# A change to a kernel

A Trainium2 kernel in raw Bass. Each change is traced through the code before it is run; then its result is given, and at the end why.

## The inputs

The reference program's inputs, by name, type and shape:

~~~text
L0_attn_x: float32 [2, 2048, 256]
L0_attn_Wq: float32 [256, 256]
L0_attn_bq: float32 [256]
L0_attn_Wk: float32 [256, 256]
L0_attn_bk: float32 [256]
L0_attn_Wv: float32 [256, 256]
L0_attn_bv: float32 [256]
L0_attn_Wo: float32 [256, 256]
L0_attn_bo: float32 [256]
L0_ffn_w1: float32 [8, 256, 128]
L0_ffn_b1: float32 [8, 128]
L0_ffn_w2: float32 [8, 128, 256]
L0_ffn_b2: float32 [8, 256]
L0_ffn_centroids: float32 [8, 256]
L0_ffn_w_route: float32 [8, 256]
L0_c: float32 [2, 256]
L0_wmod: float32 [256, 1536]
~~~

## The kernel

This version passes the check below. Parts that the changes do not touch are left out, as marked.

~~~python
import math
import concourse.bass as bass
from concourse import mybir
from contextlib import ExitStack
F32 = mybir.dt.float32
F32R = mybir.dt.float32r
ALU = mybir.AluOpType
ACT = mybir.ActivationFunctionType
AXX = mybir.AxisListType.X
P = 128
LN_EPS = 1e-5
DEN_EPS = 1e-6
# ... lines 13 to 17 left out
    def plus(self, d):
        k = self.h + d
        return Unit(self.it + k // 2 if k // 2 else self.it, k % 2, self.n_units, self.per_batch)
    def __bool__(self):
        return not isinstance(self.it, int) or 0 <= 2 * self.it + self.h < self.n_units
    def nth(self, i):
        return isinstance(self.it, int) and 2 * self.it + self.h == i
    def count(self, n=1, c=0):
        return self.it * (2 * n) + (self.h * n + c)
    def tile(self, t):
        return self.it * 4 + (2 * self.h + t)
    def batch(self):
        return self.it // (self.per_batch // 2)
def wait(eng, sem, value):
    if isinstance(value, int) and value <= 0:
# ... lines 33 to 39 stand in the diff
SINGLE_POWERS = 8
BO_STEPS = (6, 7, 8, 9, 10, 13, 14, 15)
def adaln_block(nc, x, wqkvT, rows, cols, woT, w1, w2, b2, cT, wmod, out):
    S, E = x.shape
    B = cT.shape[1]
    NE, _, HID = w1.shape
    NC = E // P
    NT = S // P
# ... lines 48 to 54 left out
    with ctx:
# ... lines 56 to 59 left out
        def sem(name):
            return ctx.enter_context(nc.semaphore(name))
        def unit(u):
            return Unit(u // 2, u % 2, NU, UPB)
# ... lines 64 to 71 left out
        x_sb = sb("x_sb", [P, NT, E])
        q_sb = sb("q_sb", [P, NT, E])
        ident = sb("ident", [P, P])
        ones_r = sb("ones_r", [P, P], F32R)
        ones_f = ones_r[:, :].bitcast(F32)
# ... lines 77 to 79 left out
        c_sb = sb("c_sb", [P, NC, B])
        c_exp = sb("c_exp", [P, NC, B])
        c_den = sb("c_den", [P, NC, B])
        c_rec = sb("c_rec", [P, NC, B])
        c_wide = sb("c_wide", [P, NC, 32])
        c_silu = c_wide[:, :, 0:B]
# ... lines 86 to 98 left out
        mod_col = sb("mod_col", [P, 4, B])
# ... lines 100 to 104 left out
        wqk_hi, wqk_lo = (setup_r[:, i * n_qk:(i + 1) * n_qk].rearrange("p (c n) -> p c n", c=NC) for i in range(2))
        wqk_raw = q_sb[:, 0:NC * 2, :].rearrange("p (c k) e -> p c (k e)", c=NC)
# ... lines 107 to 115 left out
        bqk_raw, bo_raw = setup_f[0:33, 0:2 * E], setup_f[0:B, 2 * E:3 * E]
        b2_raw = setup_f[0:NE, 3 * E:4 * E]
        mod_of = setup_f[:, 4 * E:5 * E]
        bqk_t = setup_r[0:33, 2 * n_qk:2 * n_qk + 2 * E]
# ... lines 120 to 122 left out
        bqk_r = sb("bqk_r", [P, 2 * E], F32R)
# ... lines 124 to 142 left out
        SLOTS = 4
        stats = sb("stats", [P, SLOTS + 2, 2, 6])
        mv = sb("mv", [P, SLOTS + 2, 2, 2])
        var_eps = sb("var_eps", [P, SLOTS + 2, 2])
        neg_mean = sb("neg_mean", [P, SLOTS + 2, 2])
        rstd = sb("rstd", [P, SLOTS + 2, 2])
        neg_mr = sb("neg_mr", [P, SLOTS + 2, 2])
        nat = sb("nat", [P, SLOTS, 2, E])
        nat_e = sb("nat_e", [P, 2, E])
        tr_f = sb("tr_f", [P, 2, NC, 2 * P])
        skip("ahead_of_tr", 192)
        tr_hi = sb("tr_hi", [P, 3, NC, 2 * P], F32R)
        tr_lo = sb("tr_lo", [P, 3, NC, 2 * P], F32R)
# ... lines 156 to 175 left out
        bank = [ctx.enter_context(nc.psum_tensor(f"bank{i}", [P, 512], F32)) for i in range(8)]
        chunks = "p (c n) -> p c n"
# ... lines 178 to 185 left out
        d_c = sem("d_c"); d_wmod = [sem(f"d_wmod{k}") for k in range(3)]; d_qk = [sem(f"d_qk{c}") for c in range(NC)]
        d_wo = sem("d_wo"); d_w = sem("d_w"); d_small = sem("d_small"); d_bias = sem("d_bias")
        x_in = [sem(f"x_in{h}") for h in range(2)]
        y_out = [sem(f"y_out{h}") for h in range(2)]
        const_step = sem("const_step"); const_ready = sem("const_ready")
        c_exp_ready = sem("c_exp_ready"); silu_step = sem("silu_step"); silu_ready = sem("silu_ready")
        modcol_done = sem("modcol_done"); modcol_ready = sem("modcol_ready")
        modrow_done = sem("modrow_done"); modrow_step = sem("modrow_step"); modrow_read = sem("modrow_read")
        bo_ready = sem("bo_ready"); bo_put = sem("bo_put"); bo_got = sem("bo_got"); mod_put = sem("mod_put"); mod_got = sem("mod_got")
        qk_step = sem("qk_step"); qk_ready = sem("qk_ready")
        zero_rows = sem("zero_rows"); wide_ready = sem("wide_ready"); d_wv = sem("d_wv"); zero_first = sem("zero_first"); warm_done = sem("warm_done"); ones_ready = sem("ones_ready")
        cent_done = sem("cent_done"); cent_n2_ready = sem("cent_n2_ready"); cent_ready = sem("cent_ready")
        cent_sq_ready = sem("cent_sq_ready"); route_step = sem("route_step"); route_ready = sem("route_ready")
        b2_split = sem("b2_split"); b2_ready = sem("b2_ready")
        w_hi_done = sem("w_hi_done"); w_hi_end = sem("w_hi_end"); w_ready = sem("w_ready")
# ... lines 201 to 206 stand in the diff
        f_ksum = sem("f_ksum"); f_ksrow = sem("f_ksrow"); f_step = sem("f_step"); f_kvm = sem("f_kvm")
        f_m = sem("f_m"); f_m_hi = sem("f_m_hi"); f_m_read = sem("f_m_read"); f_ready = sem("f_ready")
        o_prod = sem("o_prod"); o_den = sem("o_den"); o_z = sem("o_z"); o_qz = sem("o_qz"); o_tp = sem("o_tp")
        o_hi = sem("o_hi"); o_lo = sem("o_lo"); o_y = sem("o_y"); o_x1 = sem("o_x1")
        e_st = sem("e_st"); e_stats = sem("e_stats"); e_eps = sem("e_eps"); e_pow = sem("e_pow")
        e_rstd = sem("e_rstd"); e_xn = sem("e_xn"); e_xc = sem("e_xc")
        e_h = sem("e_h"); e_sq = sem("e_sq"); e_n2 = sem("e_n2"); e_rn = sem("e_rn")
        e_tp = sem("e_tp"); e_hi = sem("e_hi"); e_lo = sem("e_lo")
        e_route = sem("e_route"); e_lgn = sem("e_lgn"); e_gstep = sem("e_gstep"); e_cos = sem("e_cos"); e_logit = sem("e_logit"); e_gnat = sem("e_gnat")
        e_top = sem("e_top"); e_shift = sem("e_shift"); e_gexp = sem("e_gexp"); e_gT = sem("e_gT"); e_gThi = sem("e_gThi"); e_gThi2 = sem("e_gThi2"); e_gTr = sem("e_gTr")
        g_put = sem("g_put"); g_got = [sem(f"g_got{p}") for p in range(NP)]
        e_f1 = sem("e_f1"); e_gelu = sem("e_gelu"); e_mul = sem("e_mul")
        e_hhi = sem("e_hhi"); e_hlo = sem("e_hlo"); e_hlo_v = sem("e_hlo_v"); e_hlo_end = sem("e_hlo_end")
        e_f2 = sem("e_f2"); e_yg = sem("e_yg"); e_y = sem("e_y")
        last_f2 = sem("last_f2"); last_scaled = sem("last_scaled"); last_y = sem("last_y")
        met_v = sem("met_v"); met_g = sem("met_g"); met_s = sem("met_s")
# ... lines 223 to 246 left out
        def slot_of(u):
            return u.count() % SLOTS
        def rstd_call(u):
            return u if u < SINGLE_POWERS else SINGLE_POWERS + (u - SINGLE_POWERS) // 2
        def lo_calls(u, t=1):
            k = u.count()
            return 2 * k + t + 1 if k < IN_HALVES else IN_HALVES + k + 1
# ... lines 254 to 268 left out
        def _(sp):
            def load_x(it, h):
                t = it * 4 + 2 * h
                wait(sp, x_in[h], it * 16)
                sp.dma_start(x_sb[:, bass.ds(t, 2), :], x_tiles[:, bass.ds(t, 2), :]).then_inc(x_in[h], 16)
            x_tiles = x.rearrange("(t p) e -> p t e", p=P)
            out_tiles = out.rearrange("(t p) e -> p t e", p=P)
            def load_wmod(k):
                cols_k = slice(k * 2 * E, (k + 1) * 2 * E)
                sp.dma_start(wmod_sb[:, :, cols_k], wmod_chunks[:, :, cols_k]).then_inc(d_wmod[k], 16)
            load_x(0, 0)
# ... lines 280 to 286 stand in the diff
            load_x(1, 1)
            sp.dma_start(w1_raw[:, 0, :, :], w1[:, 0:P, :].rearrange("e p j -> p e j")).then_inc(d_w, 16)
            sp.dma_start(w1_raw[:, 1, :, :], w1[:, P:2 * P, :].rearrange("e p j -> p e j")).then_inc(d_w, 16)
            sp.dma_start(w2_raw, w2.rearrange("e p d -> p e d")).then_inc(d_w, 16)
            sp.dma_start(wo_sb[:, :, :], woT.rearrange("(c p) n -> p c n", p=P)).then_inc(d_wo, 16)
            for it in range(2, NU // 2):
                load_x(it, 0)
                load_x(it, 1)
# ... lines 295 to 299 left out
            for g, k in enumerate(MOD_ROWS):
# ... lines 301 to 304 left out
            def store(u):
                wait(sp, e_y, u.count(1, 1))
                sp.dma_start(out_tiles[:, bass.ds(u.tile(0), 2), :],
                             x_sb[:, bass.ds(u.tile(0), 2), :]).then_inc(y_out[u.h], 16)
# ... lines 309 to 328 left out
            for t in range(2):
                sp.wait_ge(last_y, t + 1)
                sp.dma_start(out_tiles[:, NT - 2 + t, :], x_sb[:, NT - 2 + t, :]).then_inc(y_out[1], 16)
# ... lines 332 to 334 left out
        def _(pool):
            gp = nc.gpsimd
            gp.memset(ident[:, :], 0.0).then_inc(const_step, 1)
            gp.memset(head_mask[:, :], 1.0).then_inc(const_step, 1)
            gp.memset(minus_half[:, :], -0.5)
            gp.memset(euler[:, :], math.e)
            pool.wait_ge(const_step, 2)
            gp.affine_select(out=ident[:, :], in_=ident[:, :], compare_op=ALU.not_equal, fill=1.0,
                             base=0, pattern=[[-1, P]], channel_multiplier=1).then_inc(const_step, 1)
            heads = head_mask[:, :].rearrange("p (h d) -> p h d", d=D)
            gp.affine_select(out=heads, in_=heads, compare_op=ALU.is_ge, fill=0.0,
                             base=0, pattern=[[-D, P // D], [0, D]], channel_multiplier=1).then_inc(const_step, 1)
            pool.wait_ge(const_step, 4)
            gp.affine_select(out=heads, in_=heads, compare_op=ALU.is_ge, fill=0.0,
# ... lines 349 to 359 stand in the diff
                gp.tensor_tensor(neg_mr[:, of, :], neg_mean[:, of, :], rstd[:, of, :], ALU.mult).then_inc(done, 1)
            def rstd_a(u, n=1):
                wait(pool, a_stats, u.count(1, n))
                wait(pool, a_xn, u.count(1, n - SLOTS))
                make_rstd(rstd_call(u.count()) + 1, slot_of(u), n, a_eps, a_pow, a_rstd)
            def split_lo(u):
# ... lines 366 to 368 left out
                else:
                    wait(pool, a_hi, u.count(1, 1))
                wait(pool, a_qk, u.count(2, -2))
                for t in range(2) if u.count() < IN_HALVES else (None,):
                    tok = slice(None) if t is None else slice(t * P, (t + 1) * P)
                    gp.tensor_tensor(tr_lo[:, h, :, tok], tr_f[:, h, :, tok], tr_hi[:, h, :, tok].bitcast(F32),
                                     ALU.subtract).then_inc(a_lo, 1)
            def split_weights_lo(i):
                pool.wait_ge(w_hi_end, i + 1)
                gp.tensor_tensor(weight_rows(i, 1), w_raw[:, i:i + 1, :], weight_rows(i, 0).bitcast(F32), ALU.subtract)\
                  .then_inc(w_ready, 1)
            def add_ksum(u):
# ... lines 381 to 383 left out
                gp.tensor_tensor(k_sum[:, b, :, :], k_sum[:, b, :, :], k_sb[:, u.h, :, :], ALU.add).then_inc(a_kst, 1)
            def add_bo(u):
                wait_alone(pool, met_g, a_xn, u.count(1, 1))
                xt = x_sb[:, bass.ds(u.tile(0), 2), :]
                gp.tensor_tensor(xt, xt, of_batch(mod_row[:, :, 4, :], u.batch()).to_broadcast([P, 2, E]), ALU.add)\
                  .then_inc(a_bo, 1)
            def step_a(u):
                if u.nth(UPB + 6):
                    rstd_e(unit(0))
                if any(u.nth(j) for j in range(SINGLE_POWERS - 2)):
                    rstd_a(u.plus(2))
# ... lines 395 to 398 left out
                if u.h and u.plus(3) and not any(u.nth(j) for j in range(SINGLE_POWERS - 3)):
                    rstd_a(u.plus(3), 2)
                if weights_ahead(u):
                    split_weights_lo(u.count(1, -2))
                if u.nth(UPB + 2):
                    pool.wait_ge(f_ksrow, 1)
                    gp.memset(prod[:, :, D:D + 1], DEN_EPS)
# ... lines 406 to 409 left out
                if u.nth(UPB + 4):
                    make_qz(unit(1))
                if any(u.nth(j) for j in range(UPB + 4, UPB + 7)):
                    make_prod(u.plus(-2 - UPB))
                if u.count() in BO_STEPS:
# ... lines 415 to 422 stand in the diff
                wait_alone(pool, met_g, o_z, u.count(1, 0))
                q4 = q_sb[:, bass.ds(u.tile(0), 2), :].rearrange("p t (h d) -> p t h d", d=D)
                ks = of_batch(ksum_row, u.batch()).rearrange("p o (h d) -> p o h d", d=D).to_broadcast([P, 2, NH, D])
                gp.tensor_tensor(prod[:, :, 0:D].rearrange("p (t h) d -> p t h d", t=2), q4, ks, ALU.mult)\
                  .then_inc(o_prod, 1)
            def make_qz(u):
# ... lines 429 to 433 left out
                gp.tensor_tensor(n4, q4, z4, ALU.mult).then_inc(o_qz, 1)
            def rstd_e(u):
                wait(pool, e_stats, u.count(1, 1))
                wait_alone(pool, met_g, e_xn, u.count(1, -1))
                make_rstd(u.count(1, 1), SLOTS + u.h, 1, e_eps, e_pow, e_rstd)
            def norm_e(u):
                wait(pool, e_lgn, u.count(1, -1))
                wait_alone(pool, met_g, e_sq, u.count(2, 2))
                gp.tensor_scalar(h_n2[:, u.h, :], h_n2[:, u.h, :], NORM_EPS2, None, ALU.max).then_inc(e_n2, 1)
                wait(pool, e_n2, u.count(1, 1))
                gp.tensor_tensor(h_rn[:, u.h, :], h_n2[:, u.h, :], minus_half[:, 0:2], ALU.pow)\
                  .then_inc(e_rn, 1)
            def lo_e(u, p):
# ... lines 447 to 450 left out
                gp.tensor_tensor(hid_lo[:, p, :, :], hid_g[:, p % 2, :, :], hid_hi[:, p, :, :].bitcast(F32),
                                 ALU.subtract).then_inc(e_hlo, 1)
            def exp_gates(u):
                wait(pool, e_top, u.count(1, 1))
                gp.tensor_tensor(second_by[:, :], top[:, :, 1], top[:, :, 0], ALU.subtract).then_inc(e_shift, 1)
                wait(pool, e_shift, u.count(1, 1))
                gp.tensor_tensor(g_second[:, :], euler[:, :], second_by[:, :], ALU.pow).then_inc(e_gexp, 1)
            def add_experts(u):
                wait_alone(pool, met_g, e_yg, u.count(1, 1))
                xt = x_sb[:, bass.ds(u.tile(0), 2), :]
                gp.tensor_tensor(xt, xt, y_g[:, :, :], ALU.add).then_inc(e_y, 1)
            def lo_gates(u):
# ... lines 463 to 471 left out
                gp.tensor_tensor(gT_r[32:32 + NE, u.h, :], gT_f[0:NE, u.h, :], gT_r[0:NE, u.h, :].bitcast(F32),
                                 ALU.subtract).then_inc(e_gTr, 1)
# ... lines 474 to 503 left out
            def normalise_centroids():
                pool.wait_ge(cent_n2_ready, 1)
                gp.tensor_tensor(cent_rn[:, :], cent_n2[:, :], minus_half[:, :], ALU.pow).then_inc(cent_ready, 1)
            step_a(u0)
# ... lines 508 to 511 left out
            norm_e(u0)
            make_qz(unit(2))
            add_ksum(unit(NU - 1))
            pipeline(gp, step_e, -1, 6, NU - 6)
        @block.scalar
        def _(act):
            ac = nc.scalar
            act.dma_start(c_sb[:, :, :], cT.rearrange("(c p) b -> p c b", p=P)).then_inc(d_c, 16)
            act.dma_start(bqk_raw[0:1, :], rows[:, 0:2 * E]).then_inc(d_bias, 16)
            act.dma_start(bqk_raw[32:33, :], rows[:, 0:2 * E]).then_inc(d_bias, 16)
            act.wait_ge(d_c, 16)
            ac.activation(c_exp[:, :, :], c_sb[:, :, :], ACT.Exp, scale=-1.0).then_inc(c_exp_ready, 1)
            small = [(bo_raw, rows[0, 2 * E:3 * E].partition_broadcast(B)), (cols_sb[:, :], cols), (b2_raw, b2[0:NE, :])]
# ... lines 525 to 530 stand in the diff
                wait(act, a_kv, u.count(1, 1 - SLOTS))
                for t in range(2):
                    last = ac.activation(nat[:, i, t, :], x_sb[:, u.tile(t), :], ACT.Identity,
                                         bias=neg_mr[:, i, t:t + 1], scale=rstd[:, i, t:t + 1])
                last.then_inc(a_xn, 1)
            def modulate(u, b):
                wait(act, a_tp, u.count(1, 1))
                if u.plus(-2):
                    wait(act, a_lo, lo_calls(u.plus(-2)))
                tp = bank[5][:, :].rearrange(chunks, c=NC)
                for c in range(NC):
                    last = ac.activation(tr_f[:, u.h, c, :], tp[:, c, :], ACT.Identity,
                                         bias=of_batch(mod_col[:, c, :], b), scale=of_batch(mod_col[:, 2 + c, :], b))
                last.then_inc(a_hf, 1)
            def cast_activations(u):
                wait(act, a_hf, u.count(1, 1))
                wait(act, a_qk, u.count(2, -2))
                ac.activation(tr_hi[:, u.h, :, :], tr_f[:, u.h, :, :], ACT.Copy).then_inc(a_hi_end, 1)
            def cast_weights(i):
                act.wait_ge(d_w, 48)
                ac.activation(weight_rows(i, 0), w_raw[:, i:i + 1, :], ACT.Copy).then_inc(w_hi_end, 1)
            def negative_part(u, t):
                wait(act, a_qk, u.count(2, t + 1))
                ac.activation(e_sb[:, t, :], bank[2 + t][:, :], ACT.Relu, scale=-1.0).then_inc(a_neg, 1)
            def exp_qk(u, t):
                wait(act, a_neg, u.count(2, t + 1))
                ac.activation(e_sb[:, t, :], e_sb[:, t, :], ACT.Exp, scale=-1.0).then_inc(a_exp, 1)
            def keep_ksum_kv():
                act.wait_ge(f_ksum, B)
                act.wait_ge(f_kvt, NC * B)
                ac.activation(ksum_row[:, 1, :], bank[6][:, 0:E], ACT.Copy)
                ac.activation(kv_b[:, :, :].rearrange("p c n -> p (c n)"), bank[6][:, E:2 * E], ACT.Copy).then_inc(f_ksrow, 1)
            def scale_xk(b):
                act.wait_ge(a_kv, UPB * (b + 1))
                wait(act, f_kvm, b)
                for c in range(NC):
                    last = ac.activation(xk_sb[:, c, :, 0:P],
                                         xk_bank(b)[:, c * E:(c + 1) * E].rearrange("p (k n) -> p k n", k=NC), ACT.Identity,
                                         scale=mod_col[:, 2 + c, b:b + 1])
                last.then_inc(f_acc, 1)
            def hi_m(b, product):
                act.wait_ge(f_m_read, b + 1)
                ac.activation(m_hi[:, b, :, :].rearrange("p c n -> p (c n)"), product[:, :], ACT.Copy).then_inc(f_m_hi, 1)
            def hi_o(u):
                wait(act, o_tp, u.count(1, 1))
                wait(act, o_y, u.count(1, 0))
                ac.activation(qz_hi[:, :, :].rearrange("p c n -> p (c n)"), bank[0][:, :], ACT.Copy).then_inc(o_hi, 1)
            def normalise_e(u):
# ... lines 579 to 584 left out
                for t in range(2):
                    last = ac.activation(xn[:, t, :], x_sb[:, u.tile(t), :], ACT.Identity,
                                         bias=neg_mr[:, SLOTS + u.h, t:t + 1], scale=rstd[:, SLOTS + u.h, t:t + 1])
                last.then_inc(e_xn, 1)
            def hi_e(u):
# ... lines 590 to 593 left out
                ac.activation(tr_hi[:, place_e(u), :, :].rearrange("p c n -> p (c n)"), norm_bank(u)[:, :], ACT.Copy)\
                  .then_inc(e_hi, 1)
            def square(u):
                wait(act, e_h, u.count(1, 1))
                wait(act, e_rn, u.count(1, -1))
                for t in range(2):
                    ac.activation(xn[:, t, :], nat_e[:, t, :], ACT.Square,
                                  accum_out=h_n2[:, u.h, t:t + 1]).then_inc(e_sq, 1)
            def step_a(u):
# ... lines 603 to 607 left out
                if u.plus(1):
                    modulate(u.plus(1), u.plus(1).batch())
# ... lines 610 to 622 left out
                    normalise(u.plus(2))
                if u.nth(UPB + 4):
                    hi_o(unit(0))
                if u.plus(1) and weights_late(u.plus(1)):
                    cast_weights(u.count(1, 1))
                if weights_ahead(u.plus(1)):
# ... lines 629 to 640 stand in the diff
                    act.wait_ge(d_small, 16 * N_SMALL)
                    ac.activation(b2_t, b2_raw, ACT.Copy).then_inc(b2_split, 1)
                    act.wait_ge(warm_done, 1)
                else:
                    rows = slice(32 * (part - 1), 32 * (part - 1) + NE)
                    ac.activation(b2_r[rows, :], b2_raw, ACT.Copy).then_inc(b2_ready, 1)
            def keep_gates(u):
                wait(act, e_gT, u.count(1, 1))
                wait(act, e_f2, u.count(NP, 1 - 2 * NP))
                ac.activation(gT_r[0:NE, u.h, :], gT_f[0:NE, u.h, :], ACT.Copy).then_inc(e_gThi, 1)
                ac.activation(gT_r[64:64 + NE, u.h, :], gT_f[0:NE, u.h, :], ACT.Copy).then_inc(e_gThi2, 1)
            def gelu(u, p):
                wait(act, e_f1, u.count(NP, p + 1))
                for j in range(2):
                    e = 2 * p + j
                    half = bank[2 + p][:, 2 * P * j:2 * P * (j + 1)]
                    last = ac.activation(half, half, ACT.Gelu, bias=b1_sb[:, e:e + 1])
                last.then_inc(e_gelu, 1)
            def hi_hid(u, p):
                wait(act, e_mul, u.count(NP, p + 1))
                wait(act, e_f2, u.count(NP, p + 1 - NP))
                ac.activation(hid_hi[:, p, :, :].rearrange("p j n -> p (j n)"), gated(p), ACT.Copy).then_inc(e_hhi, 1)
# ... lines 663 to 708 left out
            pipeline(ac, step_e, -1, 6, NU - 4)
        @block.tensor
        def _(pe):
            te = nc.tensor
            def mm3(out_ap, l_hi, l_lo, r_hi, r_lo, start, stop, shared=False):
                te.matmul(out_ap, l_hi, r_hi, start=start, stop=False, skip_group_check=shared)
                te.matmul(out_ap, l_hi, r_lo, start=False, stop=False, skip_group_check=shared)
                return te.matmul(out_ap, l_lo, r_hi, start=False, stop=stop, skip_group_check=shared)
            def transposes(of, to):
                dst = to[:, :].rearrange(chunks, c=NC)
                for c in range(NC):
                    for t in range(2):
# ... lines 721 to 741 stand in the diff
                wait(pe, a_fm, u.count(2, 2))
                for t in range(2):
                    for c in range(NC):
                        last = te.matmul(xk_bank(b)[:, c * E:(c + 1) * E], nat[:, slot_of(u), t, c * P:(c + 1) * P],
                                         k_sb[:, u.h, t, :], start=(first_of_batch and t == 0 and c == 0),
                                         stop=(last_of_batch and t == 1), skip_group_check=True)
                last.then_inc(a_kv, 1)
            def kv_of(b, c):
# ... lines 750 to 752 left out
                for k in range(NC):
                    last = te.matmul(kvt(b, c), wv_sb[:, k, c * P:(c + 1) * P], xk_sb[:, k, c, 0:P if b else P + B],
                                     start=(k == 0), stop=(k == NC - 1))
                last.then_inc(f_kvt, 1)
            def step_a(u):
# ... lines 758 to 761 left out
                if u.plus(1):
                    tp_a(u.plus(1))
# ... lines 764 to 779 left out
            u0 = unit(0)
            pe.wait_ge(zero_first, 1)
            for _ in range(WARM[0]):
                te.matmul(bank[3][:, 0:E], b2_r[:, 0:P], b2_r[:, :], start=True, stop=True)
            pe.wait_ge(d_wmod[0], 16)
            pe.wait_ge(silu_ready, 1)
            for k in range(4):
                for c in range(NC):
                    last = te.matmul(bank[0][:, k * B:(k + 1) * B], wmod_sb[:, c, k * P:(k + 1) * P],
# ... lines 789 to 795 stand in the diff
            def mod_rows():
                pe.wait_ge(d_wmod[1], 16)
                pe.wait_ge(d_wmod[2], 16)
                pe.wait_ge(wide_ready, 1)
                for c in range(NC):
                    for g, k in enumerate(MOD_ROWS):
# ... lines 802 to 808 stand in the diff
                pe.wait_ge(cent_sq_ready, 1)
                pe.wait_ge(modcol_ready, 1)
                for c in range(NC):
                    last = te.matmul(bank[0][:, 0:NE], ones_f, cent_sq[:, c, :], start=(c == 0), stop=(c == NC - 1))
                last.then_inc(cent_done, 1)
            step_a(unit(1))
            def sum_k(b, to):
                pe.wait_ge(a_kst, UPB * (b + 1) + 1)
                pe.wait_ge(cent_n2_ready, 1)
                for t in range(2):
                    last = te.matmul(to, ones_f, k_sum[:, b, t, :], start=(t == 0), stop=(t == 1))
                last.then_inc(f_ksum, 1)
            def make_m(b, to):
# ... lines 822 to 825 left out
                for c in range(NC):
                    last = te.matmul(to[:, c * E:(c + 1) * E], kv_m[:, c, :], wo_sb[:, c, :], start=True, stop=True)
# ... lines 828 to 833 left out
            def attend(u):
# ... lines 835 to 840 left out
                for t in range(2):
                    tok = slice(t * P, (t + 1) * P)
                    to = bank[0][:, t * E:(t + 1) * E]
                    for c in range(NC):
                        last = mm3(to, qz_hi[:, c, tok], qz_lo[:, c, tok], m_hi[:, b, c, :], m_lo[:, b, c, :],
# ... lines 846 to 852 left out
            def route(u):
# ... lines 854 to 856 left out
                for c in range(NC):
                    for k, part in enumerate((tr_hi, tr_lo)):
                        last = te.matmul(lgT, route_r[:, c, :], part[:, h, c, :],
                                         start=(c == 0 and k == 0), stop=(c == NC - 1 and k == 1))
                last.then_inc(e_route, 1)
            def first(u, p):
# ... lines 863 to 870 left out
                if u.nth(0) and p == NP - 1:
                    pe.wait_ge(a_hf, NU)
                for j in range(2):
                    e = 2 * p + j
                    to = bank[2 + p][:, 2 * P * j:2 * P * (j + 1)]
                    for c in range(NC):
                        last = mm3(to, w1_hi[:, c, e, :], w1_lo[:, c, e, :], tr_hi[:, h, c, :], tr_lo[:, h, c, :],
                                   c == 0, c == NC - 1)
                last.then_inc(e_f1, 1)
            def second(u, p):
# ... lines 881 to 888 left out
                for t in range(2):
                    tok = slice(t * P, (t + 1) * P)
                    to = sums(u, t)
                    if p == 0:
                        te.matmul(to, gT_r[:, u.h, tok], b2_r[:, :], start=(t == 0 or u.nth(NU - 1)), stop=False, skip_group_check=True)
                    for j in range(2):
                        e = 2 * p + j
                        last = mm3(to, hid_hi[:, p, j, tok], hid_lo[:, p, j, tok], w2_hi[:, e, :],
                                   w2_lo[:, e, :], False, p == NP - 1 and j == 1, True)
                last.then_inc(e_f2, 1)
            def second_at_end():
                p = NP - 1
                pe.wait_ge(e_hhi, NU * NP)
                for t in range(2):
                    for j in range(2):
                        for w2_part in (w2_hi, w2_lo):
                            te.matmul(sums(unit(NU - 1), t), hid_hi[:, p, j, t * P:(t + 1) * P],
                                      w2_part[:, 2 * p + j, :], start=False, stop=False, skip_group_check=True)
                wait(pe, *lo_made(unit(NU - 1), p))
                for t in range(2):
                    for j in range(2):
                        last = te.matmul(sums(unit(NU - 1), t), hid_lo[:, p, j, t * P:(t + 1) * P],
                                         w2_hi[:, 2 * p + j, :], start=False, stop=(j == 1), skip_group_check=True)
                    last.then_inc(last_f2, 1)
            def fill(to, n):
                for _ in range(n):
                    te.matmul(to[:, 0:E], ones_r[:, :], b2_r[:, :], start=True, stop=True)
# ... lines 916 to 968 left out
            route(u0)
            pipeline(te, step_e, -1, 6, NU - 4)
# ... lines 971 to 973 left out
        def _(dve):
            ve = nc.vector
            TT = ve.tensor_tensor
            ve.memset(b2_r[:, :].bitcast(F32), 0.0).then_inc(zero_first, 1)
            for rows in (bqk_r[:, :], gT_r[:, :, :], g_nat[:, :, :]):
                last = ve.memset(rows.bitcast(F32), 0.0)
            last.then_inc(zero_rows, 1)
            ve.memset(ones_r[:, :].bitcast(F32), 1.0).then_inc(ones_ready, 1)
            ve.memset(c_wide[:, :, B:], 0.0).then_inc(wide_ready, 1)
            def stats_of(u, h, x_ready, st, done, pooled, pooled_to):
                x_ready()
                for t in range(2):
                    last = ve.bn_stats(stats[:, h, t, :], x_sb[:, u.tile(t), :])
                last.then_inc(st, 1)
                wait(dve, pooled, pooled_to)
                wait_alone(dve, met_v, st, u.count(1, 1))
                for t in range(2):
                    last = ve.bn_aggr(mv[:, h, t, :], stats[:, h, t, :])
                last.then_inc(done, 1)
# ... lines 993 to 1036 stand in the diff
                dve.wait_ge(b2_split, 1)
                dve.wait_ge(warm_done, 1)
                TT(b2_r[64:64 + NE, :], b2_raw, b2_t.bitcast(F32), ALU.subtract).then_inc(b2_ready, 1)
            def clip_centroids():
                dve.wait_ge(cent_done, 1)
                ve.tensor_scalar(cent_n2[:, :], bank[0][:, 0:NE], NORM_EPS2, None, ALU.max).then_inc(cent_n2_ready, 1)
            def split_route():
                n = 2 * NE
                dve.wait_ge(cent_ready, 1)
                TT(route_raw[:, :, 0:NE], route_raw[:, :, 0:NE],
                   cent_rn[:, :].rearrange("p (o e) -> p o e", o=1).to_broadcast([P, NC, NE]), ALU.mult)\
                    .then_inc(route_step, 1)
                dve.wait_ge(route_step, 1)
                ve.tensor_copy(route_r[:, :, 0:n], route_raw).then_inc(route_step, 1)
                dve.wait_ge(route_step, 2)
                TT(route_r[:, :, n:2 * n], route_raw, route_r[:, :, 0:n].bitcast(F32), ALU.subtract)\
                    .then_inc(route_ready, 1)
            gates = bank[7][0:64, 0:E]
            def mod_rows_read():
                dve.wait_ge(modrow_done, 1)
                ve.tensor_scalar(gate_sign, gates, 0.0, 2.0, ALU.is_ge, ALU.mult).then_inc(modrow_step, 1)
                for g in (2, 3):
                    rows = slice(32 * g, 32 * g + B)
                    ve.tensor_scalar(mod_of[rows, :], bank[7][rows, 0:E], float(g - 2), None, ALU.add)\
                      .then_inc(modrow_step, 1)
            def mod_rows_clip():
                dve.wait_ge(modrow_step, 3)
                ve.scalar_tensor_tensor(gate_abs, gate_sign, -1.0, gates, ALU.add, ALU.mult).then_inc(modrow_read, 1)
                dve.wait_ge(modrow_read, 1)
                ve.tensor_scalar(gate_size, gate_abs, GATE_MIN, None, ALU.max).then_inc(modrow_step, 1)
                dve.wait_ge(modrow_step, 4)
                ve.scalar_tensor_tensor(mod_of[0:64, :], gate_sign, -1.0, gate_size, ALU.add, ALU.mult)\
                  .then_inc(modrow_step, 1)
            def bias_o():
                dve.wait_ge(modrow_step, 5)
                TT(ga_bo, bo_raw, mod_of[0:B, :], ALU.mult).then_inc(bo_ready, 1)
            def feature_map(u, t):
                h = u.h
                wait(dve, a_exp, u.count(2, t + 1))
                if t == 0:
                    wait(dve, a_kv, u.count(1, -1))
                    wait(dve, a_kst, u.count(1, 0))
                ve.scalar_tensor_tensor(q_sb[:, u.tile(t), :], bank[2 + t][:, 0:E], 1.0, e_sb[:, t, 0:E],
                                        ALU.add, ALU.max)
# ... lines 1081 to 1086 stand in the diff
            def split_weights(u):
                i = u.count()
                dve.wait_ge(d_w, 48)
                src = w_raw[:, i:i + 1, :]
                hi = weight_rows(i, 0)
                if weights_late(u):
                    wait(dve, w_hi_end, 3 + u.count(1, 1) - (UPB + 1))
                else:
                    ve.tensor_copy(hi, src).then_inc(w_hi_done, 1)
                    wait(dve, w_hi_done, i + 1 - 3 - 3 * (i > UPB + 3))
                TT(weight_rows(i, 1), src, hi.bitcast(F32), ALU.subtract).then_inc(w_ready, 1)
            def keep_ksum(b, sums):
                dve.wait_ge(f_ksum, b + 1)
                ve.tensor_copy(ksum_row[:, b, :], sums).then_inc(f_ksrow, 1)
            def mask_kv(b, c):
                dve.wait_ge(f_ksrow, b + 1)
                dve.wait_ge(f_kvt, NC * b + c + 1)
                made = kv_b[:, c, :] if b else kvt(b, c)[:, 0:P]
                ve.scalar_tensor_tensor(kv_b[:, c, :], ksum_row[:, b, c * P:(c + 1) * P], bv_all[:, c, b:b + 1],
                                        made, ALU.mult, ALU.add).then_inc(f_step, 1)
            def shift_bias():
                dve.wait_ge(f_kvt, NC)
                for c in range(NC):
                    last = TT(bv_all[:, c, :], kvt(0, c)[:, P:], bv_sb[:, c:c + 1].to_broadcast([P, B]), ALU.add)
                last.then_inc(f_bv, 1)
                dve.wait_ge(f_bv, 1)
            def place_kv(b):
# ... lines 1114 to 1116 left out
                TT(kv_m, kv_b, mask, ALU.mult).then_inc(f_kvm, 1)
            def scale_m(b, product):
                dve.wait_ge(f_m, b + 1)
                dve.wait_ge(mod_got, 16)
                by_chunk = product[:, :].rearrange(chunks, c=NC)
                TT(by_chunk, by_chunk, mod_row[:, b:b + 1, 0, :].to_broadcast([P, NC, E]), ALU.mult).then_inc(f_m_read, 1)
            def lo_m(b, product):
                dve.wait_ge(f_m_hi, b + 1)
                TT(m_lo[:, b, :, :].rearrange("p c n -> p (c n)"), product[:, :],
                   m_hi[:, b, :, :].rearrange("p c n -> p (c n)").bitcast(F32), ALU.subtract).then_inc(f_ready, 1)
            def denominators(u):
# ... lines 1128 to 1130 left out
                ve.tensor_reduce(den[:, :, :].rearrange("p t h -> p (t h)"), prod, axis=AXX, op=ALU.add).then_inc(o_den, 1)
                wait(dve, o_den, u.count(1, 1))
                ve.reciprocal(z_of(u), den[:, :, :]).then_inc(o_z, 1)
            def lo_o(u):
                wait(dve, o_hi, u.count(1, 1))
                TT(qz_lo[:, :, :].rearrange("p c n -> p (c n)"), bank[0][:, :],
                   qz_hi[:, :, :].rearrange("p c n -> p (c n)").bitcast(F32), ALU.subtract).then_inc(o_lo, 1)
            def add_attention(u):
                wait(dve, o_y, u.count(1, 1))
                wait(dve, a_bo, u.count(1, 1))
                xt = x_sb[:, bass.ds(u.tile(0), 2), :]
                TT(xt, xt, bank[0][:, :].rearrange("p (t e) -> p t e", t=2), ALU.add).then_inc(o_x1, 1)
# ... lines 1143 to 1146 left out
            def modulate_e(u):
# ... lines 1148 to 1150 left out
                TT(xn, xn, cb, ALU.mult).then_inc(e_xc, 1)
# ... lines 1152 to 1154 left out
                TT(nat_e[:, :, :], xn, shift_b, ALU.add).then_inc(e_h, 1)
            def lo_e(u):
                h = place_e(u)
                wait(dve, e_hi, u.count(1, 1))
                TT(tr_lo[:, h, :, :].rearrange("p c n -> p (c n)"), norm_bank(u)[:, :],
                   tr_hi[:, h, :, :].rearrange("p c n -> p (c n)").bitcast(F32), ALU.subtract).then_inc(e_lo, 1)
            def gate(u, p):
# ... lines 1162 to 1170 left out
                TT(gated(p), bank[2 + p][:, :], g_bc[:, p, :, :].rearrange("p j n -> p (j n)"), ALU.mult).then_inc(e_mul, 1)
            def lo_hid(u, p):
                wait(dve, e_hhi, u.count(NP, p + 1))
                wait(dve, e_f2, u.count(NP, p + 1 - NP))
                TT(hid_lo[:, p, :, :].rearrange("p j n -> p (j n)"), gated(p),
                   hid_hi[:, p, :, :].rearrange("p j n -> p (j n)").bitcast(F32), ALU.subtract)\
                    .then_inc(lo_made(u, p)[0], 1)
            G = 4
            def gates_a(u):
                wait(dve, e_route, u.count(1, 1))
                by_quarter = lgT.rearrange("k (t q j) -> k t q j", t=2, q=4)
                for q in range(4):
                    last = ve.transpose(lg[32 * q:32 * (q + 1), :, :], by_quarter[:, :, q, :])
# ... lines 1184 to 1187 left out
                TT(cos, cos, h_rn[:, u.h, :].rearrange("p (t k e) -> p t k e", k=1, e=1).to_broadcast([P, 2, 2, NE]),
                   ALU.mult).then_inc(e_cos, 1)
                wait(dve, e_cos, u.count(1, 1))
                ve.tensor_reduce(logit, lg.rearrange("p t (k e) -> p t e k", e=NE), axis=AXX, op=ALU.add)\
                  .then_inc(e_logit, 1)
                wait_alone(dve, met_v, e_logit, u.count(1, 1))
                for t in range(2):
                    last = ve.max(top[:, t, :], logit[:, t, :])
                last.then_inc(e_top, 1)
                wait(dve, e_top, u.count(1, 1))
                TT(first_of[:, :, :], logit, top[:, :, 0:1].to_broadcast([P, 2, NE]), ALU.is_ge)
                TT(second_of, logit, top[:, :, 1:2].to_broadcast([P, 2, NE]), ALU.is_ge).then_inc(e_gstep, 1)
            def gates_b(u):
                wait(dve, e_gstep, u.count(G, 1))
                wait(dve, e_gexp, u.count(1, 1))
                for t in range(2):
                    last = ve.scalar_tensor_tensor(g_sel[:, t, :], second_of[:, t, :], g_second[:, t:t + 1],
                                                   first_of[:, t, :], ALU.mult, ALU.max)
                last.then_inc(e_gstep, 1)
                wait(dve, e_gstep, u.count(G, 2))
                ve.tensor_reduce(g_sum[:, :], g_sel, axis=AXX, op=ALU.add).then_inc(e_gstep, 1)
                wait(dve, e_gstep, u.count(G, 3))
                ve.reciprocal(g_rec[:, :], g_sum[:, :]).then_inc(e_gstep, 1)
                wait(dve, e_gstep, u.count(G, 4))
                rec = g_rec[:, :].rearrange("p (t o) -> p t o", o=1).to_broadcast([P, 2, NE])
                TT(g_nat[:, :, 0:NE], g_sel, rec, ALU.mult).then_inc(e_gnat, 1)
# ... lines 1214 to 1221 left out
            def scale_experts(u):
# ... lines 1223 to 1225 left out
                TT(y_g, bank[6][:, :].rearrange("p (t e) -> p t e", t=2),
                   of_batch(mod_row[:, :, 3, :], b).to_broadcast([P, 2, E]), ALU.mult).then_inc(e_yg, 1)
# ... lines 1228 to 1343 left out
            for t in range(2):
                dve.wait_ge(last_f2, t + 1)
                TT(y_g[:, t, :], sums(unit(NU - 1), t), mod_row[:, B - 1, 3, :], ALU.mult).then_inc(last_scaled, 1)
                dve.wait_ge(last_scaled, t + 1)
                xt = x_sb[:, NT - 2 + t, :]
                TT(xt, xt, y_g[:, t, :], ALU.add).then_inc(last_y, 1)
def kernel(**inputs):
# ... lines 1351 to 1354 left out
    B, S, E = a["attn_x"].shape
# ... lines 1356 to 1378 left out
~~~

## The check

Each version is built for the chip and then run in the instruction-level simulator with its race detector on. The run must end, and the outputs must be finite and agree with the reference within bounds. A version can fail by a data race, a semaphore race, a deadlock, NaN or inf, wrong values, a read of memory that it has not written, or a refusal by the build. The simulator fills memory that was never written with NaN and refuses most reads of bytes that still belong to an earlier tile.

## Change 1, to the kernel above

~~~diff
--- before.py
+++ after.py
@@ -33,7 +33,7 @@
         return
     eng.wait_ge(sem, value)
 HALVES = (0, 64)
-WARM = (20, 20)
+WARM = (24, 6)
 N_SMALL = 3
 MOD_ROWS = (0, 3, 1, 2)
 IN_HALVES = 4
@@ -201,6 +201,7 @@
         a_bo = sem("a_bo")
         bqk_step = sem("bqk_step"); qk_hi_end = sem("qk_hi_end"); bqk_ready = sem("bqk_ready")
         a_st = sem("a_st"); a_eps = sem("a_eps"); a_stats = sem("a_stats"); a_pow = sem("a_pow"); a_rstd = sem("a_rstd")
+        a_tp_first = sem("a_tp_first"); a_hf_first = sem("a_hf_first"); a_hi_first = sem("a_hi_first")
         a_xn = sem("a_xn"); a_tp = sem("a_tp"); a_hf = sem("a_hf"); a_hi = sem("a_hi"); a_hi_end = sem("a_hi_end"); a_lo = sem("a_lo")
         a_qk = sem("a_qk"); a_exp = sem("a_exp"); a_neg = sem("a_neg")
         a_fm = sem("a_fm"); a_kst = sem("a_kst"); a_kv = sem("a_kv"); f_acc = sem("f_acc"); f_shift = sem("f_shift"); f_kvt = sem("f_kvt"); f_bv = sem("f_bv")
@@ -280,7 +281,8 @@
             load_wmod(0)
             for c in range(NC):
                 sp.dma_start(wqk_raw[:, c, :], wqkvT[c * P:(c + 1) * P, 0:2 * E]).then_inc(d_qk[c], 16)
-            load_x(0, 1)
+                if c == 0:
+                    load_x(0, 1)
             load_wmod(1)
             load_wmod(2)
             load_x(1, 0)
@@ -349,11 +351,12 @@
                              base=D - 1, pattern=[[D, P // D], [0, D]], channel_multiplier=-1)\
               .then_inc(const_ready, 1)
             gp.memset(k_sum[:, :, :, :], 0.0).then_inc(a_kst, 1)
-            def make_rstd(made, i, n, eps, power, done):
+            def make_rstd(made, i, n, eps, power, done, eps_made=False):
                 of = slice(i, i + n)
                 halves = minus_half[:, 0:2 * n].rearrange("p (i t) -> p i t", t=2)
-                gp.tensor_scalar(neg_mean[:, of, :], mv[:, of, :, 0], -1.0, None, ALU.mult)
-                gp.tensor_scalar(var_eps[:, of, :], mv[:, of, :, 1], LN_EPS, None, ALU.add).then_inc(eps, 1)
+                if not eps_made:
+                    gp.tensor_scalar(neg_mean[:, of, :], mv[:, of, :, 0], -1.0, None, ALU.mult)
+                    gp.tensor_scalar(var_eps[:, of, :], mv[:, of, :, 1], LN_EPS, None, ALU.add).then_inc(eps, 1)
                 wait(pool, eps, made)
                 gp.tensor_tensor(rstd[:, of, :], var_eps[:, of, :], halves, ALU.pow).then_inc(power, 1)
                 wait(pool, power, made)
@@ -415,8 +418,10 @@
                     pool.wait_ge(bo_got, 16)
                     add_bo(unit(BO_STEPS.index(u.count())))
             u0 = unit(0)
-            rstd_a(u0)
-            rstd_a(u0.plus(1))
+            make_rstd(1, 0, 1, a_eps, a_pow, a_rstd, eps_made=True)
+            pool.wait_ge(d_qk[1], 16)
+            gp.tensor_copy(wqk_hi[:, 1, :], wqk_raw[:, 1, :]).then_inc(qk_hi_end, 1)
+            make_rstd(2, 1, 1, a_eps, a_pow, a_rstd, eps_made=True)
             def make_prod(u):
                 if u.nth(5):
                     pool.wait_ge(f_ksrow, B)
@@ -525,6 +530,10 @@
             assert len(small) == N_SMALL
             for to, of in small:
                 act.dma_start(to, of).then_inc(d_small, 16)
+            act.wait_ge(zero_rows, 1)
+            act.wait_ge(d_bias, 32)
+            ac.activation(bqk_t[32:33, :], bqk_raw[32:33, :], ACT.Copy).then_inc(bqk_step, 1)
+            ac.activation(bqk_r[0:1, :], bqk_raw[0:1, :], ACT.Copy).then_inc(bqk_ready, 1)
             def normalise(u):
                 i = slot_of(u)
                 wait(act, a_rstd, rstd_call(u.count()) + 1)
@@ -629,12 +638,19 @@
                     cast_weights(u.count(1, -1))
             u0 = unit(0)
             normalise(u0)
-            act.wait_ge(d_qk[1], 16)
-            ac.activation(wqk_hi[:, 1, :], wqk_raw[:, 1, :], ACT.Copy).then_inc(qk_hi_end, 1)
+            act.wait_ge(ones_ready, 1)
+            act.wait_ge(modcol_done, 1)
+            mc = bank[0][:, 0:4 * B].rearrange("p (k b) -> p k b", b=B)
+            ac.activation(mod_col[:, 0:2, :], mc[:, 0:2, :], ACT.Copy)
+            ac.activation(mod_col[:, 2:4, :], mc[:, 2:4, :], ACT.Identity, bias=ones_f[:, 0:1]).then_inc(modcol_ready, 1)
             act.wait_ge(modcol_ready, 1)
-            modulate(u0, 0)
-            act.wait_ge(a_hf, 1)
-            ac.activation(tr_hi[:, 0, :, :], tr_f[:, 0, :, :], ACT.Copy).then_inc(a_hi, 1)
+            tp_first = bank[5][:, :].rearrange(chunks, c=NC)
+            for c, (tp_done, hf, hi) in enumerate(((a_tp_first, a_hf_first, a_hi_first), (a_tp, a_hf, a_hi))):
+                act.wait_ge(tp_done, 1)
+                ac.activation(tr_f[:, 0, c, :], tp_first[:, c, :], ACT.Identity,
+                              bias=mod_col[:, c, 0:1], scale=mod_col[:, 2 + c, 0:1]).then_inc(hf, 1)
+                act.wait_ge(hf, 1)
+                ac.activation(tr_hi[:, 0, c, :], tr_f[:, 0, c, :], ACT.Copy).then_inc(hi, 1)
             normalise(u0.plus(1))
             def split_b2_hi(part):
                 if part == 0:
@@ -721,21 +737,37 @@
                         last = te.transpose(dst[:, c, t * P:(t + 1) * P], of[:, t, c * P:(c + 1) * P],
                                             ident[:, :])
                 return last
+            def tp_first():
+                pe.wait_ge(a_xn, 1)
+                dst = bank[5][:, :].rearrange(chunks, c=NC)
+                for c, done in enumerate((a_tp_first, a_tp)):
+                    for t in range(2):
+                        last = te.transpose(dst[:, c, t * P:(t + 1) * P], nat[:, 0, t, c * P:(c + 1) * P], ident[:, :])
+                    last.then_inc(done, 1)
             def tp_a(u):
                 wait(pe, a_xn, u.count(1, 1))
                 wait(pe, a_hf, u.count(1, 0))
                 transposes(nat[:, slot_of(u), :, :], bank[5]).then_inc(a_tp, 1)
             def qk(u, t):
                 h = u.h
-                wait(pe, a_lo, lo_calls(u, t))
+                if not u.nth(0) or t:
+                    wait(pe, a_lo, lo_calls(u, t))
                 tok = slice(t * P, (t + 1) * P)
                 wait(pe, a_fm, u.count(2, t - 1))
                 for c in range(NC):
+                    if u.nth(0) and t == 0:
+                        pe.wait_ge(a_hi if c else a_hi_first, 1)
+                        pe.wait_ge(qk_ready, c + 1)
+                        for w in (wqk_hi, wqk_lo):
+                            te.matmul(bank[2][:, :], tr_hi[:, 0, c, 0:P], w[:, c, :], start=(c == 0 and w is wqk_hi), stop=False)
+                        pe.wait_ge(a_lo, c + 1)
+                        te.matmul(bank[2][:, :], tr_lo[:, 0, c, 0:P], wqk_hi[:, c, :], start=False, stop=False)
+                        continue
                     mm3(bank[2 + t][:, :], tr_hi[:, h, c, tok], tr_lo[:, h, c, tok],
                         wqk_hi[:, c, :], wqk_lo[:, c, :], c == 0, False)
                 if u.nth(0) and t == 0:
                     pe.wait_ge(ones_ready, 1)
-                    pe.wait_ge(bqk_ready, 1)
+                    pe.wait_ge(bqk_ready, 2)
                 te.matmul(bank[2 + t][:, :], ones_r[:, :], bqk_r[:, :], start=False, stop=True).then_inc(a_qk, 1)
             def xk(u):
                 b, first_of_batch, last_of_batch = u.batch(), u.nth(0) or u.nth(UPB), u.nth(UPB - 1) or u.nth(NU - 1)
@@ -789,7 +821,7 @@
                                      c_silu[:, c, :], start=(c == 0), stop=(c == NC - 1))
             last.then_inc(modcol_done, 1)
             pe.wait_ge(const_ready, 1)
-            tp_a(u0)
+            tp_first()
             for _ in range(WARM[1]):
                 last = te.matmul(bank[3][:, 0:E], b2_r[:, 0:P], b2_r[:, :], start=True, stop=True)
             last.then_inc(warm_done, 1)
@@ -802,7 +834,6 @@
                         last = te.matmul(bank[7][32 * g:32 * (g + 1), 0:E], c_wide[:, c, :],
                                          wmod_sb[:, c, (2 + k) * E:(3 + k) * E], start=(c == 0), stop=(c == NC - 1))
                 last.then_inc(modrow_done, 1)
-            pe.wait_ge(qk_ready, NC)
             step_a(u0)
             mod_rows()
             def sum_centroids():
@@ -993,44 +1024,47 @@
             def stats_a(u):
                 pooled_to = rstd_call(u.count(1, -SLOTS)) + 1 if u.plus(-SLOTS) else 0
                 stats_of(u, slot_of(u), lambda: dve.wait_ge(x_in[u.h], (u.it + 1) * 16), a_st, a_stats, a_rstd, pooled_to)
-            u0 = unit(0)
-            stats_a(u0)
-            dve.wait_ge(c_exp_ready, 1)
-            ve.tensor_scalar(c_den[:, :, :], c_exp[:, :, :], 1.0, None, ALU.add).then_inc(silu_step, 1)
-            dve.wait_ge(silu_step, 1)
-            ve.reciprocal(c_rec[:, :, :], c_den[:, :, :]).then_inc(silu_step, 1)
-            dve.wait_ge(silu_step, 2)
-            TT(c_silu[:, :, :], c_sb[:, :, :], c_rec[:, :, :], ALU.mult).then_inc(silu_ready, 1)
-            dve.wait_ge(zero_rows, 1)
-            dve.wait_ge(d_bias, 32)
-            ve.tensor_copy(bqk_t[32:33, :], bqk_raw[32:33, :]).then_inc(bqk_step, 1)
-            ve.tensor_copy(bqk_r[0:1, :], bqk_raw[0:1, :])
-            dve.wait_ge(bqk_step, 1)
-            TT(bqk_r[32:33, :], bqk_raw[32:33, :], bqk_t[32:33, :].bitcast(F32), ALU.subtract).then_inc(bqk_ready, 1)
+            def eps_a(u):
+                i = slot_of(u)
+                dve.wait_ge(a_stats, u.count(1, 1))
+                ve.tensor_scalar(neg_mean[:, i, :], mv[:, i, :, 0], -1.0, None, ALU.mult)
+                ve.tensor_scalar(var_eps[:, i, :], mv[:, i, :, 1], LN_EPS, None, ALU.add).then_inc(a_eps, 1)
             def low_weights(c):
                 TT(wqk_lo[:, c, :], wqk_raw[:, c, :], wqk_hi[:, c, :].bitcast(F32), ALU.subtract)\
                   .then_inc(qk_ready, 1)
-            dve.wait_ge(d_qk[0], 16)
-            ve.tensor_copy(wqk_hi[:, 0, :], wqk_raw[:, 0, :]).then_inc(qk_step, 1)
-            dve.wait_ge(qk_step, 1)
-            low_weights(0)
-            dve.wait_ge(modcol_done, 1)
-            mc = bank[0][:, 0:4 * B].rearrange("p (k b) -> p k b", b=B)
-            ve.tensor_copy(mod_col[:, 0:2, :], mc[:, 0:2, :])
-            ve.tensor_scalar(mod_col[:, 2:4, :], mc[:, 2:4, :], 1.0, None, ALU.add).then_inc(modcol_ready, 1)
             def split_a(u):
                 h = u.h
                 wait(dve, a_hf, u.count(1, 1))
                 wait(dve, a_qk, u.count(2, -2))
                 ve.tensor_copy(tr_hi[:, h, :, :], tr_f[:, h, :, :]).then_inc(a_hi, 1)
+            u0 = unit(0)
+            dve.wait_ge(x_in[0], 16)
+            ve.bn_stats(stats[:, 0, 0, :], x_sb[:, 0, :])
+            dve.wait_ge(c_exp_ready, 1)
+            ve.tensor_scalar(c_den[:, :, :], c_exp[:, :, :], 1.0, None, ALU.add).then_inc(silu_step, 1)
+            ve.bn_stats(stats[:, 0, 1, :], x_sb[:, 1, :]).then_inc(a_st, 1)
+            dve.wait_ge(silu_step, 1)
+            ve.reciprocal(c_rec[:, :, :], c_den[:, :, :]).then_inc(silu_step, 1)
+            dve.wait_ge(a_st, 1)
+            for t in range(2):
+                last = ve.bn_aggr(mv[:, 0, t, :], stats[:, 0, t, :])
+            last.then_inc(a_stats, 1)
+            dve.wait_ge(silu_step, 2)
+            TT(c_silu[:, :, :], c_sb[:, :, :], c_rec[:, :, :], ALU.mult).then_inc(silu_ready, 1)
+            eps_a(u0)
+            dve.wait_ge(bqk_step, 1)
+            TT(bqk_r[32:33, :], bqk_raw[32:33, :], bqk_t[32:33, :].bitcast(F32), ALU.subtract).then_inc(bqk_ready, 1)
+            dve.wait_ge(d_qk[0], 16)
+            ve.tensor_copy(wqk_hi[:, 0, :], wqk_raw[:, 0, :]).then_inc(qk_step, 1)
+            dve.wait_ge(qk_step, 1)
+            low_weights(0)
             stats_a(u0.plus(1))
-            dve.wait_ge(d_qk[1], 16)
+            eps_a(u0.plus(1))
             dve.wait_ge(qk_hi_end, 1)
             low_weights(1)
-            dve.wait_ge(a_hi, 1)
-            for t in range(2):
-                tok = slice(t * P, (t + 1) * P)
-                TT(tr_lo[:, 0, :, tok], tr_f[:, 0, :, tok], tr_hi[:, 0, :, tok].bitcast(F32), ALU.subtract).then_inc(a_lo, 1)
+            for c, hi in enumerate((a_hi_first, a_hi)):
+                dve.wait_ge(hi, 1)
+                TT(tr_lo[:, 0, c, :], tr_f[:, 0, c, :], tr_hi[:, 0, c, :].bitcast(F32), ALU.subtract).then_inc(a_lo, 1)
             dve.wait_ge(d_small, 16 * N_SMALL)
             TT(cent_sq[:, :, :], route_raw[:, :, 0:NE], route_raw[:, :, 0:NE], ALU.mult).then_inc(cent_sq_ready, 1)
             def split_b2():
@@ -1081,6 +1115,7 @@
                 ve.scalar_tensor_tensor(k_sb[:, h, t, :], bank[2 + t][:, E:2 * E], 1.0, e_sb[:, t, E:2 * E],
                                         ALU.add, ALU.max).then_inc(a_fm, 1)
             def keep_shifts():
+                dve.wait_ge(modcol_ready, 1)
                 for c in range(NC):
                     last = ve.tensor_copy(xk_sb[:, c, :, P:], mod_col[:, c:c + 1, :].to_broadcast([P, NC, B]))
                 last.then_inc(f_shift, 1)
~~~

### Trace

1. Hunks in order:
 - `WARM` becomes (24, 6): warm-up matmuls into banks 3, counts only.
 - New semaphores `a_tp_first`, `a_hf_first`, `a_hi_first`.
 - SP: `load_x(0, 1)` moves between the two `wqk_raw` loads.
 - Pool: `make_rstd` gains `eps_made`. Units 0 and 1 skip the `neg_mean`/`var_eps` instructions, and Pool takes the copy to `wqk_hi[:, 1, :]` (`qk_hi_end`).
 - ACT: the copies to `bqk_t[32:33]` and `bqk_r[0:1]`; `mod_col` from bank 0; unit 0's modulation and cast split by chunk c.
 - PE: `tp_first` into bank 5 split by chunk; `qk` for unit 0, t=0 waits per chunk; `bqk_ready` goes to 2; the wait `qk_ready, NC` is removed.
 - DVE: start reordered, `eps_a` added, bias copies and `mod_col` removed, `tr_lo` split by chunk; `keep_shifts` waits on `modcol_ready`.

2. WARM. Both loops run at least once, so `last` exists and `warm_done` still receives one increment. The reads of `b2_r` follow `zero_first`. Closed.

3. SP. `load_x(0, 1)` has t = 2 and calls `wait(sp, x_in[1], 0)`, which returns at once. `load_x(1, 1)` later waits for 16, so two loads on `x_in[1]` are never in flight together. The destinations `x_sb` tiles 2-3 and `wqk_raw` in `q_sb` are separate tensors. Closed.

4. Are `neg_mean` and `var_eps` present when Pool reads them? For unit 0, DVE waits `a_st` 1, runs both `bn_aggr` and raises `a_stats` to 1. `eps_a(u0)` waits for 1, writes `neg_mean[:, 0]`, then `var_eps[:, 0]` with `a_eps` 1. Pool's `wait(pool, eps, made)` has made=1. For unit 1, `u.count(1, 1)` = 2, and `stats_a` gives `a_stats` 2 and `a_eps` 2, which matches `make_rstd(2, 1, ...)`. For unit 2, Pool itself makes the third `a_eps` increment, after having waited for 2, so no other increment can meet that wait. The increment sits on the second DVE instruction; the VectorE queue is strict FIFO, and `neg_mean` is read by Pool only after two further waits (`eps`, `power`). Closed.

5. Split `bn_stats` for unit 0. Slot 0 entry 0, then entry 1 with `a_st` 1; `bn_aggr` follows `wait_ge(a_st, 1)`. The unit 1 call raises `a_st` to 2, as `u.count(1, 1)` requires. `silu_step` counts 1 and 2 as before, each waited on before its reader. The body of `wait_alone` is left out; this start now uses one call fewer, and no printed line waits on `met_v`. Closed on the printed lines.

6. Pool copy to `wqk_hi[:, 1, :]`. It is SBUF to SBUF, legal for GpSimd, after `d_qk[1]` 16. DVE's `low_weights(1)` waits `qk_hi_end` 1, so raw data and hi part are both ordered. Deadlock? DVE issues `eps_a(u0.plus(1))` before waiting on `qk_hi_end`; Pool copies before waiting on `a_eps` 2. Neither waits on something behind the other. Closed.

7. Bias rows. ACT waits `zero_rows` 1 and `d_bias` 32, writes `bqk_t[32:33]` (`bqk_step` 1), then `bqk_r[0:1]` (`bqk_ready` +1). DVE waits `bqk_step`, which carries the DMA wait with it, and writes `bqk_r[32:33]` (`bqk_ready` +1). PE waits for 2, the total, so either order is safe. All operands start at partition 0 or 32. Closed.

8. `mod_col` on ACT. `modcol_done` orders the bank 0 matmuls before the reads. `ones_ready` orders `ones_f` = 1.0, a fp32 [P, 1] bias, so the result is mc + 1 as before. PE's next printed bank 0 write, `sum_centroids`, waits `modcol_ready`. `keep_shifts` waits for it too, and ACT waits before its own scale/bias reads. The old DVE write has no leftover reader among the printed lines. Closed.

9. `tp_first` against the modulation. PE: c=0 transposes t=0 and t=1 into `dst[:, 0, 0:256]`, which is bank 5 columns 0-255, and raises `a_tp_first`. With no wait, it goes on to c=1, `dst[:, 1, 0:256]`, bank 5 columns 256-511, and raises `a_tp`. ACT: for c=0, `act.wait_ge(tp_done, 1)` with `tp_done` = `a_tp_first`, then an activation reads `tp_first[:, 0, :]`, bank 5 columns 0-255 on all 128 partitions. Do the bytes overlap? No. Does anything hold PE's c=1 writes until this read is over, or the read until c=1 is done? PE has no wait between chunks, and ACT meets `a_tp` only on the second trip. The pair is therefore unordered, with a TensorE write and a ScalarE read in one bank and the same four quadrants. The Trainium skill's PSUM page says two engines on one bank × quadrant collide even at disjoint columns, that the hardware does not arbitrate, and that the guard must be by bank.

10. Might another edge order step 9's pair? ACT before that point waits `modcol_done` 1, which PE raised before `tp_first`, so it bounds nothing later. `modcol_ready` is ACT's own. PE's `pe.wait_ge(a_xn, 1)` precedes both chunks. In time, after `a_xn` ACT has two small activations to do while PE does four fp32 transposes, so the windows are close and may or may not overlap; no semaphore separates them. In the old code `modulate(u0, 0)` waited `a_tp` 1, after all four transposes. The finding stands.

11. Do neighbouring lines share such a pattern? `second_at_end` raises `last_f2` after t=0 while t=1 goes on, but `start=(t == 0 or u.nth(NU - 1))` fits separate banks for the last unit; the definition of `sums` is left out. `keep_ksum_kv` and `shift_bias` wait for the full count before reading. The printed code supplies nothing that makes step 9 safe.

12. Later users of bank 5. `tp_a` for unit 1 waits `a_hf` ≥ 1, raised after ACT's c=1 read, and ACT's queue is strict FIFO, so the c=0 read is over as well. Closed.

13. `tr_hi`, `tr_lo` and `qk`. ACT waits `hf` before each cast. DVE waits `a_hi_first` and then `a_hi`, giving `a_lo` 1 and 2. In `qk(u0, 0)`, c=0 waits `a_hi_first` 1, `qk_ready` 1, `a_lo` 1; c=1 waits `a_hi` 1, `qk_ready` 2, `a_lo` 2. Only c=0 with `wqk_hi` has start=True; three products per chunk accumulate, and the bias matmul stops the group. t=1 waits `lo_calls` = 2 and uses both chunks. The removed `qk_ready, NC` wait is covered by c=1. Later `a_hi` and `a_lo` totals (1 and 2 after unit 0) are unchanged. Closed.

14. Deadlock over the whole start: DVE gives `silu_ready` and `a_eps` 1; Pool gives `a_rstd` 1; ACT gives `a_xn` 1; PE gives `modcol_done`, then transposes; ACT, DVE and PE then follow the chunk chain. `eps_a` for unit 1 depends only on `x_in[1]` and earlier DVE work. No cycle.

15. Weighing. Values, counts and initialisation all close. One fault remains: ACT's read of chunk 0 in bank 5 beside PE's unordered transposes of chunk 1 in the same bank. A detector that judges by ordering per bank meets it on every schedule; one that judges by exact bytes, or by actual overlap in time, could let it through. The forecast is a PSUM bank conflict at bank 5, with some chance of passing.

Verdict before the run: it fails with a data race (chance of passing: 38 in 100).

### Result

The version failed with a data race.

~~~text
PsumBankConflict: PSUM bank conflict (core 0): Activation READ(bank5) and the earlier PE WRITE(bank5) both use PSUM bank 5, partitions 0-31, and nothing orders them: the earlier instruction is PE instruction #36 and engine Activation is only synchronized with PE instructions through #34.
Prior Instruction I-2098 :  PE Matmult out=[dt.float32@bank5_set+384:[[512, 128], [1, 128]]] in=[dt.float32@ident_set:[[128, 128], [1, 128]], dt.float32@nat_set+384:[[2048, 128], [1, 128]]] start_tensor_calc=True stop_tensor_calc=True is_transpose=True tile_size=(128, 128) tile_position=(0, 0)  update:S[a_tp]++1
Current Instruction I-1168 : ACT Activation wait:S[a_tp_first]>=1 out=[dt.float32@tr_f_set:[[1024, 128], [1, 256]]] in=[dt.float32@bank5_set:[[512, 128], [1, 256]], dt.float32@mod_col_set:[[8, 128], [1, 1]], dt.float32@mod_col_set+4:[[8, 128], [1, 1]], 0] func=ActivationFunctionType.Identity  update:S[a_hf_first]++1
~~~

## Trying a fix

Step 9 holds: PE instruction #36 is the last chunk 1 transpose into bank 5 from column 384, while Activation, waiting for `a_tp_first`, is synchronized only through #34. A repair needs separate banks or an order; bank 7, first written in print by `mod_rows`, keeps the overlap.

~~~diff
--- before.py
+++ after.py
@@ -645,8 +645,8 @@
             ac.activation(mod_col[:, 2:4, :], mc[:, 2:4, :], ACT.Identity, bias=ones_f[:, 0:1]).then_inc(modcol_ready, 1)
             act.wait_ge(modcol_ready, 1)
-            tp_first = bank[5][:, :].rearrange(chunks, c=NC)
+            tp_first = (bank[5][:, 0:2 * P], bank[7][:, 0:2 * P])
             for c, (tp_done, hf, hi) in enumerate(((a_tp_first, a_hf_first, a_hi_first), (a_tp, a_hf, a_hi))):
                 act.wait_ge(tp_done, 1)
-                ac.activation(tr_f[:, 0, c, :], tp_first[:, c, :], ACT.Identity,
+                ac.activation(tr_f[:, 0, c, :], tp_first[c], ACT.Identity,
                               bias=mod_col[:, c, 0:1], scale=mod_col[:, 2 + c, 0:1]).then_inc(hf, 1)
                 act.wait_ge(hf, 1)
@@ -740,8 +740,7 @@
             def tp_first():
                 pe.wait_ge(a_xn, 1)
-                dst = bank[5][:, :].rearrange(chunks, c=NC)
-                for c, done in enumerate((a_tp_first, a_tp)):
+                for c, (to, done) in enumerate(((bank[5], a_tp_first), (bank[7], a_tp))):
                     for t in range(2):
-                        last = te.transpose(dst[:, c, t * P:(t + 1) * P], nat[:, 0, t, c * P:(c + 1) * P], ident[:, :])
+                        last = te.transpose(to[:, t * P:(t + 1) * P], nat[:, 0, t, c * P:(c + 1) * P], ident[:, :])
                     last.then_inc(done, 1)
             def tp_a(u):
~~~

Chunk 0 is now alone in bank 5 and chunk 1 in bank 7, so neither read shares a bank with an unordered transpose. `tp_a` for unit 1 waits for `a_hf`, raised by the bank 7 read, and `mod_rows` runs after `step_a(u0)`. No count changes. The risks are an earlier use of bank 7 in left-out lines and a second fault hidden by the early stop, such as the Pool copy into `wqk_hi`. A pass is likely. Chance of passing: 82 in 100.

The patched version passed the check.

The pass bears out bank separation. The patch cures the fault: each read now has its own bank, no wait is added, and chunk 1's transposes may still overlap chunk 0's read. It gives up only the use of bank 7 at the start; left-out uses of that bank rest on this simulator pass, and the patched version was not run on a chip. The change's other hunks, such as the Pool copy, were not tested alone.

## Why change 1 failed

The deciding rule is that of the Trainium skill's PSUM page: two engines must be kept apart by bank and 32-partition quadrant, whatever columns they touch. Before the change, one `a_tp` increment followed the last transpose and `modulate(u0, 0)` waited for it, so no write to the bank was outstanding when ACT read it.

A chip is exposed too. The same page reports a TensorE write against a ScalarE read, disjoint columns included, raising `PSUM_COLLISION`, and colliding reads mostly get wrong data. Whether these short instructions overlap in time on a chip was not measured.

The trace in hindsight. The forecast was right. Step 9 decided it, and step 10 tested the other edges and kept it. The result settles step 15's doubt: for two engines in PSUM, the detector judges by bank and 32-partition quadrant and by ordering, not by bytes.

Step 4 credits `stats_a` with `a_eps` 2; of `a_stats` and `a_eps`, `stats_a` raises only `a_stats`, and `eps_a` makes the `a_eps` increment. The count itself is right.

Step 11 is too broad where it says "`keep_ksum_kv` and `shift_bias` wait for the full count". `keep_ksum_kv` waits for `NC * B`, but `shift_bias` waits for `f_kvt` at `NC`, batch 0's share, and reads only `kvt(0, c)`. The step's remark on `sums` rests on a left-out definition. Step 5's "no printed line waits on `met_v`" rests on the left-out body of `wait_alone`, to which printed lines pass `met_v`.

To carry over. When one completion signal on PSUM output is split into several so that a reader on another engine starts early, check that the writes still to come use another bank or other 32-partition quadrants, or are ordered after the read; separate columns of the same bank do not help.
